# A change to a kernel

A Trainium2 kernel in raw Bass. Each change is traced through the code before it is run; then its result is given, and at the end why.

## The inputs

From the reference program:

~~~python
kernel_name = 'mk_decoder_postln_d4_seqx_r8_01f4f5'
~~~

The reference program's inputs, by name, type and shape:

~~~text
x: float32 [16, 128, 128]
ctx_1024: float32 [16, 128, 128]
mask_BxS2_bk1: bool [16, 128]
mask_BxS2_bk0: bool [16, 128]
L0_attn_Wq: float32 [128, 1024]
L0_attn_bq: float32 [1024]
L0_attn_Wkv: float32 [128, 256]
L0_attn_bkv: float32 [256]
L0_attn_Wo: float32 [1024, 128]
L0_xattn_Wq: float32 [128, 128]
L0_xattn_bq: float32 [128]
L0_xattn_Wk: float32 [128, 128]
L0_xattn_bk: float32 [128]
L0_xattn_Wv: float32 [128, 128]
L0_xattn_bv: float32 [128]
L0_xattn_Wo: float32 [128, 128]
L0_xattn_bo: float32 [128]
L0_ffn_router_w: float32 [8, 128]
L0_ffn_gate_w: float32 [8, 128, 256]
L0_ffn_gate_b: float32 [8, 256]
L0_ffn_up_w: float32 [8, 128, 256]
L0_ffn_up_b: float32 [8, 256]
L0_ffn_down_w: float32 [8, 256, 128]
L0_ffn_down_b: float32 [8, 128]
L1_attn_qkv_w: float32 [128, 384]
L1_attn_qkv_b: float32 [384]
L1_attn_proj_w: float32 [128, 128]
L1_attn_proj_b: float32 [128]
L1_attn_rel_bias: float32 [127, 16]
L1_xattn_Wq: float32 [128, 128]
L1_xattn_bq: float32 [128]
L1_xattn_Wk: float32 [128, 128]
L1_xattn_bk: float32 [128]
L1_xattn_Wv: float32 [128, 128]
L1_xattn_bv: float32 [128]
L1_xattn_Wo: float32 [128, 128]
L1_xattn_bo: float32 [128]
L1_ffn_We: float32 [8, 128, 128]
L1_ffn_be: float32 [8, 128]
L1_ffn_Wg: float32 [128, 8]
L1_ffn_bg: float32 [8]
L2_attn_W_Q: float32 [128, 128]
L2_attn_W_K: float32 [128, 128]
L2_attn_W_V: float32 [128, 128]
L2_attn_W_O: float32 [128, 128]
L2_xattn_Wq: float32 [128, 1024]
L2_xattn_Wkv: float32 [128, 2048]
L2_xattn_Wo: float32 [1024, 128]
L2_xattn_bo: float32 [128]
L2_ffn_w_gate: float32 [384, 128]
L2_ffn_w_up: float32 [384, 128]
L2_ffn_w_down: float32 [128, 384]
L3_attn_Wq: float32 [128, 128]
L3_attn_Wk: float32 [128, 128]
L3_attn_Wv: float32 [128, 128]
L3_attn_Wo: float32 [128, 128]
L3_xattn_g1: float32 [128]
L3_xattn_b1: float32 [128]
L3_xattn_g2: float32 [128]
L3_xattn_b2: float32 [128]
L3_xattn_Wq: float32 [128, 1024]
L3_xattn_Wkv: float32 [128, 2048]
L3_xattn_Wout: float32 [1024, 128]
L3_ffn_ln_gamma: float32 [128]
L3_ffn_ln_beta: float32 [128]
L3_ffn_fc1_q: int32 [128, 512]
L3_ffn_fc1_scales: float32 [1, 512]
L3_ffn_fc1_bias: float32 [512]
L3_ffn_fc2_q: int32 [512, 128]
L3_ffn_fc2_scales: float32 [4, 128]
L3_ffn_fc2_bias: float32 [128]
~~~

## The kernel

This version passes the check below. Parts that the changes do not touch are left out, as marked.

~~~python
from contextlib import ExitStack
import numpy as np
import concourse.bass as bass
from concourse import mybir
F32 = mybir.dt.float32
BF16 = mybir.dt.bfloat16
I32 = mybir.dt.int32
U8 = mybir.dt.uint8
ALU = mybir.AluOpType
ACT = mybir.ActivationFunctionType
AX = mybir.AxisListType
B, S, D = 16, 128, 128
G = 4
NIT = B // G
P = 128
EPS = 1e-5
NEG = -1e30
# ... lines 18 to 32 stand in the diff
UNITS = {"mqa": 2, "h8": 4, "h8r": 4, "moe": 8, "lin": 2, "h64c": 4, "h64m": 8, "ffn": 2}
SOFTMAX = ("mqa", "h8", "h8r", "h64m", "h64c")
STAGES = {
    "scores": tuple(UNITS),
    "negmax": ("mqa", "h8", "h8r", "h64m"),
    "clip": ("h64c",),
# ... lines 39 to 43 left out
    "pt_act": ("h64m",),
    "pt_dve": ("mqa", "h8", "h8r", "h64c"),
    "acc": ("moe", "lin", "ffn"),
# ... lines 47 to 51 left out
LOOP_A = [
    Layer("L0_attn", "mqa", mask="causal"),
    Layer("L0_xattn", "h8", mask="causal", ctx=True, bias=True, out_bias=True),
    Layer("L0_ffn", "moe"),
    Layer("L1_attn", "h8", mask="relpos", bias=True, out_bias=True),
    Layer("L1_xattn", "h8", ctx=True, bias=True, out_bias=True),
    Layer("L1_ffn", "lin"),
    Layer("L2_attn", "h8r", mask="causal"),
    Layer("L2_xattn", "h64c", ctx=True, out_bias=True),
# ... lines 61 to 63 left out
LOOP_C = [
    Layer("L3_attn", "h8r", mask="causal"),
    Layer("L3_xattn", "h64m", mask="keys"),
    Layer("L3_ffn", "ffn"),
]
class Plan:
    def __init__(self, layers, order=None):
        self.layers = layers
        self.steps = order or [(L, b) for L in range(len(layers)) for b in range(G)]
        self.before = {s: self.steps.index((L - 1, b)) for s, (L, b) in enumerate(self.steps) if L}
        self.units, self.first, self.last = [], [], []
        for s, (L, b) in enumerate(self.steps):
            self.first.append(len(self.units))
# ... lines 77 to 90 stand in the diff
                self.after.setdefault(2 * self.last[s] + half, []).append((what, s))
        self.uses = []
        for n in self.slots():
            for half in (0, 1):
                for what, s in self.after.get(2 * n + half, []):
                    if what == "output" and self.kind(s) in SOFTMAX:
                        self.uses.append((s, "y", "dve"))
                    if what == "turn":
                        self.uses.append((s, "xT", "act"))
            self.uses += self.early.get(n, [])
        normalised = [(half, s) for half in self.after for what, s in self.after[half] if what == "normalise"]
        assert sorted(normalised) == sorted(normalised, key=lambda x: x[1])
        self.at = {(s, name): u for u, (s, name, _) in enumerate(self.uses)}
    def rest(self, s):
        return 3 if self.kind(s) in SOFTMAX and not self.tight(s) else 2
    def tight(self, s):
        return self.kind(s) in ("mqa", "lin") or self.next_kind(s) in ("lin", "ffn")
# ... lines 108 to 118 left out
    def affine_next(self, s):
        return self.next_kind(s) in ("h64m", "ffn")
    def rest(self, s):
        tight = self.kind(s) in ("mqa", "lin") or self.next_kind(s) in ("lin", "ffn")
        if tight or self.kind(s) not in SOFTMAX:
            parts = [("output", 4), ("normalise", 6)]
        else:
            parts = [("output", 7), ("normalise", 9)]
        at = parts[-1][1]
        if self.affine_next(s):
            at += 2
            parts.append(("normalise_again", at))
        if self.next_kind(s):
# ... lines 132 to 138 stand in the diff
    def count(self, stage, n):
        return sum(self.kind(s) in STAGES[stage] for s, _ in self.units[:n + 1])
    def used_by(self, eng, u):
        return sum(e == eng for _, _, e in self.uses[:u + 1])
def heads_view(ap, n):
    return ap.rearrange("p (n k) -> p n k", n=n)
def over(ap, n):
    return ap.unsqueeze(1).to_broadcast([ap.shape[0], n, ap.shape[1]])
def along(ap, n):
    return ap.unsqueeze(2).to_broadcast([ap.shape[0], ap.shape[1], n])
def quantised_ffn(nc, sb, sem, scope, w, w_in, dram, cols, state, state_t, ident, neg_half, banks, q_in, fc1_q, fc2_q):
    NT, FC = B * S, 3
    QMAX = 32767.0
    wq = sb("wq", [P, 9, D], scope=scope)
    wr = sb("wr", [P, 9, D], scope=scope)
    wt = sb("wt", [P, 9, D], scope=scope)
# ... lines 155 to 157 left out
    xq = sb("xq", [P, B, D], scope=scope)
# ... lines 159 to 168 left out
    R = sb("b_r", [P, B, D], scope=scope)
# ... lines 170 to 179 left out
    with nc.Block() as block:
        @block.sync
        def _(sp):
# ... lines 183 to 188 left out
        def _(dve):
# ... lines 190 to 260 left out
            def stats(g):
# ... lines 262 to 264 left out
                dve.tensor_tensor(R[:, sl, :], heads_view(banks[u % 8][:, :], 4), state[:, sl, :], ALU.add).then_inc(down_taken, 1)
# ... lines 266 to 284 left out
        def _(pool):
# ... lines 286 to 299 left out
        def _(pe):
            pe.wait_ge(wq_ready, 1)
            for u in range(N_W):
                for j in range(3):
                    mm = pe.transpose(banks[u][:, j * P:(j + 1) * P], wr[:, 3 * u + j, :], ident)
                mm.then_inc(bank_full, 1)
            for t in range(N_X):
                pe.wait_ge(xq_ready, t + 1)
                for j in range(4):
                    mm = pe.transpose(banks[N_W + t][:, j * P:(j + 1) * P], xq[:, 4 * t + j, :], ident)
# ... lines 310 to 318 left out
            for g in range(4):
                u = N_W + N_X + N_H + g
                for j in range(4):
                    t = 4 * g + j
                    for c in range(FC):
                        mm = pe.matmul(banks[u % 8][:, j * D:(j + 1) * D], hid[:, c, t * S:(t + 1) * S], wt[:, 6 + c, :], start=c == 0, stop=c == FC - 1)
                mm.then_inc(bank_full, 1)
            for g in range(4):
                u = N_W + N_X + N_H + 4 + g
                pe.wait_ge(x_ready, g + 1)
                for j in range(4):
                    mm = pe.transpose(banks[u % 8][:, j * S:(j + 1) * S], state[:, 4 * g + j, :], ident)
                mm.then_inc(bank_full, 1)
        @block.scalar
        def _(act):
            for u in range(N_W):
                act.wait_ge(bank_full, u + 1)
                act.activation(wt[:, 3 * u:3 * u + 3, :], heads_view(banks[u][:, 0:3 * P], 3), ACT.Copy).then_inc(bank_taken, 1)
# ... lines 337 to 357 left out
            for g in range(4):
                u = N_W + N_X + N_H + 4 + g
                act.wait_ge(bank_full, u + 1)
                act.activation(state_t[:, 4 * g:4 * g + 4, :], heads_view(banks[u % 8][:, :], 4), ACT.Copy).then_inc(bank_taken, 1)
def decoder_kernel(nc, dram, out, cols):
    ctx = ExitStack()
    with ctx:
        def sb(name, shape, dt=F32, scope=ctx):
            return scope.enter_context(nc.sbuf_tensor(name, shape, dt))
        def sem(name):
            return ctx.enter_context(nc.semaphore(name))
# ... lines 369 to 389 left out
        score_bank = [ctx.enter_context(nc.psum_tensor(f"score_bank{i}", [P, 512], F32)) for i in range(3)]
# ... lines 391 to 393 left out
        const = sb("const", [P, sum(n for _, n in cols["const"].values())])
        ident = part(const, "const", "ident")
# ... lines 396 to 401 left out
        state = sb("state", [P, B, D])
        def run_loop(tag, plan, w, scope, last_loop, state_t=None):
            X = sb(tag + "x", [P, G, D], scope=scope)
            XT = sb(tag + "xt", [P, G, S], scope=scope)
            XR = sb(tag + "xr", [P, G, D], scope=scope)
            R = sb(tag + "r", [P, G, D], scope=scope)
            st6 = sb(tag + "st6", [P, G, 6], scope=scope)
# ... lines 409 to 415 stand in the diff
            rinv = sb(tag + "rinv", [P, 4, 4], scope=scope)
            OT = sb(tag + "ot", [P, 2, 8, S], scope=scope)
            QK = sb(tag + "qk", [P, 2, 2, S], scope=scope)
            RT2 = sb(tag + "rt", [P, 2, 2, S], scope=scope)
            Qg = sb(tag + "qg", [P, 2, 4, S], scope=scope)
            Km = sb(tag + "km", [P, 2, 4, S], scope=scope)
            Vm = sb(tag + "vm", [P, 2, 4, D], scope=scope)
            Qz = sb(tag + "qz", [P, 2, 8, 2, S], scope=scope)
# ... lines 424 to 430 stand in the diff
                CX = sb(tag + "cx", [P, G, D], scope=scope)
                LH = sb(tag + "lh", [P, G, D], scope=scope)
                st6b = sb(tag + "st6b", [P, G, 6], scope=scope)
                mv2 = sb(tag + "mv2", [P, G, 2], scope=scope)
# ... lines 435 to 438 left out
            else:
                CT = sb(tag + "ct", [P, G, S], scope=scope)
                Q8 = sb(tag + "q8", [P, 3, 8, S], scope=scope)
                K8 = sb(tag + "k8", [P, 3, S], scope=scope)
                V8 = sb(tag + "v8", [P, 3, D], scope=scope)
                mask_u8 = sb(tag + "mask_u8", [P, G, S], U8, scope=scope)
                clip_hi = sb(tag + "clip_hi", [P, G, S], scope=scope)
# ... lines 446 to 456 left out
            with nc.Block() as block:
                @block.vector
                def _(dve):
                    dve.memset(Km[:, :, :, :], 0.0)
                @block.gpsimd
                def _(pool):
# ... lines 463 to 466 left out
            names = [plan.layers[L].name for L, _ in plan.steps]
            def used(eng, s, name):
                u = plan.at[s, name]
# ... lines 470 to 473 left out
            def state_t_ready(eng, s):
                if s not in plan.before:
# ... lines 476 to 479 left out
                else:
                    after_reader(eng, plan.before[s], "xT")
            def state_ready(eng, s):
                if s not in plan.before:
# ... lines 484 to 487 left out
                else:
                    eng.wait_ge(sems["x_ready"], plan.before[s] + 1)
            def weights(eng, s):
                eng.wait_ge(w_in[names[s]], 16)
            def W(s, name):
                return part(w[names[s]], names[s], name)
            def routed(s):
                return sum(plan.kind(t) in ("moe", "lin") for t in range(s + 1))
            def second_of(n):
                s, i, kind, _ = plan.unit(n)
                return value_bank if kind in ("moe", "ffn") and i % 2 else second_bank
            def out_before(n):
                k = 0
                for m in range(min(n, plan.n)):
                    s, i, kind, _ = plan.unit(m)
                    k += kind in ("mqa", "h64c", "h64m") or (kind in ("h8", "h8r") and i == 3)
                return k
            with nc.Block() as block:
                @block.sync
                def _(sp):
# ... lines 508 to 520 left out
                def _(pe):
                    def open_use(s, name):
                        u = plan.at[s, name]
# ... lines 524 to 526 left out
                    def project(s, name):
# ... lines 528 to 531 left out
                        if name not in ("gateT", "biases") and kind != "h64m":
                            state_t_ready(pe, s)
                        kv = XT
                        if plan.layer(s).ctx and name != "q0" and name != "q1":
                            pe.wait_ge(sems["ctx_in"], 16)
                            kv = CT
                        xt = XT[:, b, :]
                        if kind == "mqa" and name != "kv":
                            for j in range(4):
                                h = 4 * int(name[1]) + j
                                mm = pe.matmul(bank[:, j * S:(j + 1) * S], W(s, "Wq")[:, h * P:(h + 1) * P], xt, start=True, stop=True)
# ... lines 543 to 545 left out
                        elif name == "qk":
                            pe.matmul(bank[:, 0:S], W(s, "Wq"), xt, start=True, stop=True)
                            mm = pe.matmul(bank[:, S:2 * S], W(s, "Wk"), kv[:, b, :], start=True, stop=True)
                            if kind == "h8r":
                                pe.matmul(bank[:, 2 * S:3 * S], W(s, "Wq_turned"), xt, start=True, stop=True)
                                mm = pe.matmul(bank[:, 3 * S:4 * S], W(s, "Wk_turned"), xt, start=True, stop=True)
                        elif name == "v":
                            mm = pe.matmul(bank[:, 0:D], kv[:, b, :], W(s, "Wv"), start=True, stop=True)
                        elif name == "router":
                            mm = pe.matmul(bank[:, 0:64], xt, W(s, "Wr"), start=True, stop=True)
                        elif name == "gateT":
                            pe.wait_ge(sems["route_ready"], routed(s))
                            mm = pe.transpose(bank[0:NE, 0:P], gatew[:, b, :], ident)
                        elif name == "biases":
                            after_reader(pe, s, "gateT")
                            mm = pe.matmul(bank[:, 0:D], gatewT[:, b, :], W(s, "be")[0:NE, :], start=True, stop=True)
                        elif kind == "h64c":
                            half = int(name[1])
                            for j in range(4):
                                c = 4 * half + j
                                to = bank[:, j * S:(j + 1) * S]
                                if name[0] == "q":
                                    mm = pe.matmul(to, W(s, "Wq")[:, c * P:(c + 1) * P], xt, start=True, stop=True)
                                if name[0] == "k":
                                    mm = pe.matmul(to, W(s, "Wk")[:, c * P:(c + 1) * P], CT[:, b, :], start=True, stop=True)
                            if name[0] == "v":
                                mm = pe.matmul(bank[:, :], CT[:, b, :], W(s, "Wv")[:, half * 512:(half + 1) * 512], start=True, stop=True)
                        else:
                            if name == "c":
                                pe.wait_ge(sems["ctx_norm"], 1)
                            else:
                                after_reader(pe, s, "c")
                                after_reader(pe, plan.before[s], "xT")
                                i = int(name[1])
                            if name == "c":
                                mm = pe.transpose(bank[:, 0:S], CX[:, b, :], ident)
                            elif name[0] == "q":
                                for j in range(4):
                                    c = 4 * i + j
                                    mm = pe.matmul(bank[:, j * S:(j + 1) * S], W(s, "Wq")[:, c * P:(c + 1) * P], KV[:, b, 1, :], start=True, stop=True)
                            elif name[0] == "k":
                                for j in range(2):
                                    c = 2 * i + j
                                    mm = pe.matmul(bank[:, j * 256:(j + 1) * 256], W(s, "Wk")[:, c * P:(c + 1) * P],
                                                   KV[:, b, :, :].rearrange("p a k -> p (a k)"), start=True, stop=True)
                            else:
                                mm = pe.matmul(bank[:, :], KV[:, b, i // 2, :], W(s, "Wv")[:, (i % 2) * 512:(i % 2 + 1) * 512], start=True, stop=True)
                        mm.then_inc(sems["proj_ready"], 1)
                    def scores(n):
                        s, i, kind, b = plan.unit(n)
                        bank = score_bank[n % 3]
                        if n >= 3:
                            k3 = plan.unit(n - 3)[2]
                            done = {"moe": ("gate_done", "gate"), "lin": ("acc_done", "acc"), "ffn": ("silu_done", "silu"),
                                    "h64c": ("clip_done", "clip")}.get(k3, ("exp_done", "exp"))
                            pe.wait_ge(sems[done[0]], plan.count(done[1], n - 3))
                        if i == 0:
                            if kind in SOFTMAX:
                                for name, _, _ in EARLY[kind]:
                                    if name[0] != "v":
                                        after_reader(pe, s, name)
                            if kind in ("moe", "lin"):
# ... lines 608 to 610 left out
                            if kind in ("h8", "h8r"):
                                pe.wait_ge(sems["masked"], (1 + sum(plan.kind(t) in ("h8", "h8r") for t in range(s))))
                            if kind == "h64m" and b == 0:
# ... lines 614 to 623 left out
                        elif mask == "relpos":
                            pe.matmul(bank[:, :], ident, W(s, "relpos")[:, i * 512:(i + 1) * 512], start=True, stop=False)
                        if kind == "mqa":
                            for j in range(4):
                                mm = pe.matmul(bank[:, j * S:(j + 1) * S], Q8[:, plan.ring(s, 3), 4 * i + j, :], K8[:, plan.ring(s, 3), :], start=False, stop=j == 3)
                        elif kind in ("h8", "h8r"):
                            mm = pe.matmul(bank[:, :], Qg[:, plan.ring(s, 2), i, :], Km[:, plan.ring(s, 2), :, :].rearrange("p j k -> p (j k)"), start=mask is None, stop=True)
                        elif kind == "h64c":
                            for j in range(4):
                                mm = pe.matmul(bank[:, j * S:(j + 1) * S], Qz[:, plan.ring(s, 2), 2 * i + j // 2, j % 2, :], K64[:, plan.ring(s, 2), 2 * i + j // 2, :], start=True, stop=True)
                        elif kind == "h64m":
                            for j in range(2):
                                mm = pe.matmul(bank[:, j * 256:(j + 1) * 256], Qz[:, plan.ring(s, 2), i, j, :], K64[:, plan.ring(s, 2), i, :], start=False, stop=j == 1)
                        elif kind == "moe":
                            for j in range(4):
                                c = (2 * i + j % 2) * P
                                mm = pe.matmul(bank[:, j * S:(j + 1) * S], W(s, "gate_w" if j < 2 else "up_w")[:, c:c + P], XT[:, b, :], start=True, stop=True)
                        elif kind == "lin":
                            mm = pe.matmul(bank[:, :], XT[:, b, :], W(s, "We")[:, i * 512:(i + 1) * 512], start=True, stop=True)
# ... lines 643 to 647 left out
                    def second(n):
                        s, i, kind, b = plan.unit(n)
# ... lines 650 to 652 left out
                        before = [k for k in range(n) if plan.unit(k)[2] in STAGES["second"] and second_of(k) is bank]
                        if before:
                            kb = plan.unit(before[-1])[2]
                            stage = "acc" if kb in ("moe", "ffn") else "pt_act" if kb in STAGES["pt_act"] else "pt_dve"
                            pe.wait_ge(sems["acc_done" if stage == "acc" else stage], plan.count(stage, before[-1]))
                        if bank is value_bank and out_before(n):
                            pe.wait_ge(sems["out_taken"], out_before(n))
# ... lines 660 to 675 stand in the diff
                        if kind not in SOFTMAX:
                            return
                        stage = "pt_act" if kind in STAGES["pt_act"] else "pt_dve"
                        if i == 0:
                            for name, _, _ in EARLY[kind]:
# ... lines 681 to 690 left out
                        if kind == "mqa":
                            mm = pe.matmul(value_bank[:, :], V8[:, plan.ring(s, 3), :], pt, start=True, stop=True)
                        elif kind in ("h8", "h8r"):
                            for j in range(4):
                                mm = pe.matmul(value_bank[32 * j:32 * j + 32, 0:S], Vm[:, plan.ring(s, 2), i, 32 * j:32 * j + 32], pt[:, j * S:(j + 1) * S], start=i == 0, stop=i == 3)
                        elif kind == "h64c":
# ... lines 697 to 707 left out
                    def output(s):
                        bank = open_use(s, "y")
                        pe.wait_ge(sems["out_taken"], out_before(plan.last[s] + 1))
                        chunks = 1 if plan.kind(s) in ("h8", "h8r") else 8
                        for c in range(chunks):
                            mm = pe.matmul(bank[:, 0:D], OT[:, plan.ring(s, 2), c, :], W(s, "Wo")[:, c * D:(c + 1) * D], start=c == 0, stop=c == chunks - 1)
                        mm.then_inc(sems["proj_ready"], 1)
                    def turn(s):
                        b = plan.steps[s][1]
                        bank = open_use(s, "xT")
                        if plan.affine_next(s):
                            pe.wait_ge(sems["norm2_ready"], 1 + sum(plan.affine_next(t) for t in range(s)))
                            mm = pe.transpose(bank[:, 0:S], LH[:, b, :], ident)
                        else:
                            pe.wait_ge(sems["x_ready"], s + 1)
                            mm = pe.transpose(bank[:, 0:S], X[:, b, :], ident)
                        mm.then_inc(sems["proj_ready"], 1)
                    def after(half):
                        for what, s in plan.after.get(half, []):
                            if what == "output" and plan.kind(s) in SOFTMAX:
                                output(s)
                            if what == "turn":
# ... lines 730 to 737 stand in the diff
                            values(n - 1)
                        after(2 * n + 1)
                        for s, name, _ in plan.early.get(n, []):
                            project(s, name)
                @block.scalar
                def _(act):
                    def take(s, name):
                        kind, b = plan.kind(s), plan.steps[s][1]
                        u = plan.at[s, name]
                        bank = proj_bank[u % N_PROJ]
                        act.wait_ge(sems["proj_ready"], u + 1)
                        if name == "qk":
                            if b == 0:
                                weights(act, s)
                            act.activation(QK[:, plan.ring(s, 2), 0, :], bank[:, 0:S], ACT.Identity, bias=W(s, "bq"))
                            for j in range(4):
                                rows = slice(32 * j, 32 * j + 32)
                                op = act.activation(Km[rows, plan.ring(s, 2), j, :], bank[rows, S:2 * S], ACT.Identity, bias=W(s, "bk")[rows, :])
# ... lines 756 to 762 left out
                        elif name[0] == "q":
                            half = int(name[1])
                            for j in range(2):
                                op = act.activation(Qz[64 * j:64 * j + 64, plan.ring(s, 2), 4 * half:4 * half + 4, j, :],
                                                    heads_view(bank[64 * j:64 * j + 64, :], 4), ACT.Copy, scale=0.125)
# ... lines 768 to 770 left out
                        else:
                            to = plan.next_kind(s)
                            if to == "h64m":
# ... lines 774 to 785 left out
                    def front(n):
                        s, i, kind, b = plan.unit(n)
                        if kind in SOFTMAX:
                            heads, width = (2, 256) if kind == "h64m" else (4, S)
                            if kind == "h64c":
                                act.wait_ge(sems["clip_done"], plan.count("clip", n))
# ... lines 792 to 798 stand in the diff
                                    op = act.activation(p, score_bank[n % 3][:, j * width:(j + 1) * width], ACT.Exp,
                                                        bias=negmax[:, n % 4, j:j + 1], accum_out=rsum[:, n % 4, j:j + 1])
                            op.then_inc(sems["exp_done"], 1)
                        elif kind == "moe":
                            if i == 0 and b == 0:
                                weights(act, s)
                            act.wait_ge(sems["scores_ready"], n + 1)
                            for j in range(2):
                                op = act.activation(HS[:, n % 3, j, :], score_bank[n % 3][:, j * S:(j + 1) * S], ACT.Silu,
                                                    bias=W(s, "gate_b")[:, 2 * i + j:2 * i + j + 1])
                            op.then_inc(sems["silu_done"], 1)
# ... lines 810 to 816 stand in the diff
                        kind = plan.unit(n)[2]
                        if kind in STAGES["pt_act"]:
                            act.wait_ge(sems["second_ready"], plan.count("second", n))
                            m = plan.count("second", n) - 1
                            act.activation(PT[:, n % 2, :], second_of(n)[:, :], ACT.Copy).then_inc(sems["pt_act"], 1)
                    def outs(n):
                        s, i, kind, b = plan.unit(n)
                        if kind in ("h8", "h8r") and i < 3 or kind not in SOFTMAX:
                            return
                        act.wait_ge(sems["values_ready"], plan.count("values", n))
                        if kind == "mqa":
                            if i == 0 and b == 0:
                                weights(act, s)
                            op = act.activation(OT[:, plan.ring(s, 2), 4 * i:4 * i + 4, :], heads_view(value_bank[:, :], 4), ACT.Identity, bias=W(s, "bkv")[:, 1:2])
                        elif kind == "h8" and plan.layer(s).bias:
                            op = act.activation(OT[:, plan.ring(s, 2), 0, :], value_bank[:, 0:S], ACT.Identity, bias=W(s, "bv"))
                        elif kind == "h8r":
                            op = act.activation(OT[:, plan.ring(s, 2), 0, :], value_bank[:, 0:S], ACT.Copy)
                        elif kind == "h64c":
                            op = act.activation(OT[:, plan.ring(s, 2), 2 * i:2 * i + 2, :], heads_view(value_bank[:, 0:2 * S], 2), ACT.Copy)
# ... lines 837 to 843 left out
                    def after(half):
                        for what, s in plan.after.get(half, []):
                            if what == "turn":
                                take(s, "xT")
                    if last_loop:
# ... lines 849 to 856 stand in the diff
                            outs(n - 1)
                        after(2 * n + 1)
                        for s, name, eng in plan.early.get(n, []):
                            if eng == "act":
# ... lines 861 to 864 left out
                def _(dve):
# ... lines 866 to 870 left out
                    def take(s, name):
                        kind, b = plan.kind(s), plan.steps[s][1]
                        u = plan.at[s, name]
                        bank = proj_bank[u % N_PROJ]
                        dve.wait_ge(sems["proj_ready"], u + 1)
                        if kind == "mqa" and name != "kv":
                            half = int(name[1])
                            op = dve.tensor_tensor(Q8[:, plan.ring(s, 3), 4 * half:4 * half + 4, :], heads_view(bank[:, :], 4), qpe[:, 4 * half:4 * half + 4, :], ALU.add)
                        elif kind == "mqa":
                            dve.scalar_tensor_tensor(K8[:, plan.ring(s, 3), :], bank[:, 0:S], D ** -0.5, kpe[:, :], ALU.mult, ALU.add)
                            op = dve.tensor_copy(V8[:, plan.ring(s, 3), :], bank[:, S:2 * S])
                        elif name == "qk":
                            if b == 0:
                                weights(dve, s)
                            dve.tensor_tensor(QK[:, plan.ring(s, 2), :, :], heads_view(bank[:, 0:2 * S], 2), over(W(s, "cos"), 2), ALU.mult)
                            op = dve.tensor_tensor(RT2[:, plan.ring(s, 2), :, :], heads_view(bank[:, 2 * S:4 * S], 2), over(W(s, "sin"), 2), ALU.mult)
                        elif name == "v":
                            op = dve.tensor_tensor(Vm[:, plan.ring(s, 2), :, :], over(bank[:, 0:D], 4), value_pick, ALU.mult)
                        elif name == "router":
                            if b == 0:
                                weights(dve, s)
                            if kind == "lin":
                                op = dve.tensor_tensor(lg[:, b, :], bank[:, 0:NE], W(s, "bg"), ALU.add)
                            else:
                                op = dve.tensor_copy(lg[:, b, :], bank[:, 0:NE])
                        elif name == "biases":
                            state_ready(dve, s)
                            op = dve.tensor_tensor(R[:, b, :], bank[:, 0:D], X[:, b, :], ALU.add)
                        elif name[0] == "k":
                            i = int(name[1])
                            n = 4 if kind == "h64c" else 2
                            op = dve.tensor_copy(K64[:, plan.ring(s, 2), n * i:n * i + n, :], heads_view(bank[:, :], n))
# ... lines 903 to 906 left out
                        if name == "qk":
# ... lines 908 to 915 left out
                    def rank_experts(s):
                        b = plan.steps[s][1]
                        mine, other = along(lg[:, b, :], NE), over(lg[:, b, :], NE)
# ... lines 919 to 931 left out
                    def front(n):
                        s, i, kind, b = plan.unit(n)
                        bank = score_bank[n % 3]
                        if kind in STAGES["negmax"]:
                            heads = 2 if kind == "h64m" else 4
                            dve.wait_ge(sems["scores_ready"], n + 1)
                            dve.tensor_reduce(negmax[:, n % 4, 0:heads], heads_view(bank[:, :], heads), axis=AX.X, op=ALU.max, negate=True).then_inc(sems["negmax_ready"], 1)
                        elif kind == "h64c":
# ... lines 940 to 951 stand in the diff
                        s, i, kind, b = plan.unit(n)
                        if kind in SOFTMAX:
                            heads = 2 if kind == "h64m" else 4
                            dve.wait_ge(sems["exp_done"], plan.count("exp", n))
                            dve.reciprocal(rinv[:, n % 4, 0:heads], rsum[:, n % 4, 0:heads]).then_inc(sems["rsum_ready"], 1)
                    def back(n):
                        s, i, kind, b = plan.unit(n)
                        if kind in STAGES["pt_dve"]:
                            m = plan.count("second", n) - 1
                            dve.wait_ge(sems["second_ready"], m + 1)
                            dve.tensor_copy(PT[:, n % 2, :], second_of(n)[:, :]).then_inc(sems["pt_dve"], 1)
                        elif kind in STAGES["acc"]:
                            k = plan.count("acc", n)
                            if i == 0 and kind == "ffn":
                                dve.wait_ge(sems["acc_start"], 1 + sum(plan.kind(t) == "ffn" for t in range(s)))
                            elif i == 0:
                                after_reader(dve, s, "biases")
                            else:
                                dve.wait_ge(sems["acc_done"], k - 1)
                            if kind == "lin":
                                dve.wait_ge(sems["scores_ready"], n + 1)
                                for j in range(4):
                                    e = 4 * i + j
                                    op = dve.scalar_tensor_tensor(R[:, b, :], score_bank[n % 3][:, j * D:(j + 1) * D], gatew[:, b, e:e + 1], R[:, b, :], ALU.mult, ALU.add)
                                    if j < 3:
                                        link(op)
                            else:
                                m = plan.count("second", n) - 1
                                dve.wait_ge(sems["second_ready"], m + 1)
                                by = gatew[:, b, i:i + 1] if kind == "moe" else 0.5
                                op = dve.scalar_tensor_tensor(R[:, b, :], second_of(n)[:, 0:D], by, R[:, b, :], ALU.mult, ALU.add)
                            op.then_inc(sems["acc_done"], 1)
                    def add_and_stats(s):
                        b, kind = plan.steps[s][1], plan.kind(s)
                        if kind in SOFTMAX:
                            u = plan.at[s, "y"]
# ... lines 988 to 992 left out
                            dve.tensor_tensor(R[:, b, :], proj_bank[u % N_PROJ][:, 0:D], (XR if plan.layer(s).out_bias else X)[:, b, :], ALU.add).then_inc(sems["proj_by_dve"], 1)
                            after_reader(dve, s, "y")
                        else:
                            dve.wait_ge(sems["acc_done"], plan.count("acc", plan.last[s]))
# ... lines 997 to 1015 left out
                    def after(half):
                        for what, s in plan.after.get(half, []):
# ... lines 1018 to 1042 left out
                    else:
                        dve.wait_ge(sems["mask_in"], 16)
                        dve.tensor_scalar(clip_hi[:, :, :], mask_u8[:, :, :], 10.0, -5.0, ALU.mult, ALU.add).then_inc(sems["keymask_ready"], 1)
                    for n in plan.slots():
# ... lines 1047 to 1057 stand in the diff
                            if eng == "dve":
                                take(s, name)
                        for s in plan.choice.get(n, []):
                            rank_experts(s)
                @block.gpsimd
                def _(pool):
# ... lines 1064 to 1068 left out
                    def spread(s):
                        if plan.kind(s) == "h8r":
                            pool.wait_ge(sems["rope_ready"], 1 + sum(plan.kind(t) == "h8r" for t in range(s)))
                        else:
                            after_reader(pool, s, "qk")
                        pool.tensor_tensor(Qg[:, plan.ring(s, 2), :, :], over(QK[:, plan.ring(s, 2), 0, :], 4), along(head_scale, S), ALU.mult).then_inc(sems["masked"], 1)
                    def residual(s):
# ... lines 1076 to 1079 left out
                        pool.tensor_tensor(XR[:, b, :], X[:, b, :], W(s, "bo"), ALU.add).then_inc(sems["resid_ready"], 1)
# ... lines 1081 to 1083 left out
                        link(pool.tensor_tensor(R[:, b, :], X[:, b, :], half_b2[:, :], ALU.add))
                        pool.tensor_tensor(R[:, b, :], R[:, b, :], X[:, b, :], ALU.add).then_inc(sems["acc_start"], 1)
                    def probabilities(n):
                        s, i, kind, b = plan.unit(n)
# ... lines 1088 to 1094 stand in the diff
                            b = plan.steps[s][1]
                            if what == "output":
                                pool.wait_ge(sems["var_ready"], s + 1)
                                pool.tensor_tensor(rstd[:, b:b + 1], ve[:, b:b + 1], neg_half[:, 0:1], ALU.pow).then_inc(sems["rstd_ready"], 1)
                            if what == "normalise" and plan.affine_next(s):
                                pool.wait_ge(sems["stat2_ready"], 1 + sum(plan.affine_next(t) for t in range(s)))
                                pool.tensor_tensor(rstd2[:, b:b + 1], ve2[:, b:b + 1], neg_half[:, 0:1], ALU.pow).then_inc(sems["rstd2_ready"], 1)
                    if last_loop:
                        pool.wait_ge(sems["ctx_stats"], 1)
                        pool.tensor_tensor(rstd2[:, :], ve2[:, :], neg_half[:, :], ALU.pow).then_inc(sems["ctx_rstd"], 1)
# ... lines 1105 to 1121 stand in the diff
        with ExitStack() as scope:
            w = {}
            for layer in LOOP_A:
                w[layer.name] = sb("w_" + layer.name, [P, sum(n for _, n in cols[layer.name].values())], scope=scope)
            qpe = sb("qpe", [P, 8, S], scope=scope)
            kpe = sb("kpe", [P, S], scope=scope)
            with nc.Block() as block:
                @block.sync
                def _(sp):
# ... lines 1131 to 1134 left out
                def _(dve):
                    dve.wait_ge(w_in["const"], 16)
                    dve.tensor_copy(ident_b[:, :], ident)
                    dve.tensor_copy(causal_b[:, :, :], over(part(const, "const", "causal"), 4))
                @block.gpsimd
                def _(pool):
# ... lines 1141 to 1144 left out
                    pool.tensor_tensor(qpe[:, :, :], over(pe_t, 8), along(part(w["L0_attn"], "L0_attn", "bq"), S), ALU.add)
                    pool.tensor_scalar(kpe[:, :], pe_t, part(w["L0_attn"], "L0_attn", "bkv")[:, 0:1], D ** -0.5, ALU.add, ALU.mult)
            run_loop("a_", Plan(LOOP_A, ORDER_A), w, scope, False)
        with ExitStack() as scope:
            w = {}
            for layer in LOOP_C:
                w[layer.name] = sb("w_" + layer.name, [P, sum(n for _, n in cols[layer.name].values())], scope=scope)
# ... lines 1152 to 1155 left out
            fc2 = sb("fc2", [P, 4, D], scope=scope)
            half_b2 = sb("half_b2", [P, D], scope=scope)
            state_t = sb("state_t", [P, B, S], scope=scope)
            with ExitStack() as own:
                quantised_ffn(nc, sb, sem, own, w, w_in, dram, cols, state, state_t, ident, neg_half,
                              score_bank + [second_bank, value_bank] + proj_bank, q_in, fc1_q, fc2_q)
            with nc.Block() as block:
                @block.vector
                def _(dve):
# ... lines 1165 to 1168 left out
                    dve.scalar_tensor_tensor(fc2[:, :, :].rearrange("p c d -> p (c d)"), fc2_q[:, :], -128.0, part(ffn, "L3_ffn", "fc2_s"), ALU.add, ALU.mult)
# ... lines 1170 to 1182 left out
def constants():
# ... lines 1184 to 1191 left out
    ang = pos * np.exp(f(-np.log(10000.0)) * np.arange(0, D, 2, dtype=f) / f(D))[None, :]
    pe = np.zeros((S, D), f)
    pe[:, 0::2], pe[:, 1::2] = np.sin(ang), np.cos(ang)
    return [("ident", np.eye(P, dtype=f)), ("group", group), ("vpick", vpick), ("lower", lower), ("causal", causal), ("pe", pe.T)]
def laid_out(i):
# ... lines 1197 to 1216 left out
    for n in ("L0_xattn", "L1_xattn"):
        packs[n] = [(k, i[f"{n}_{k}"]) for k in ("Wq", "Wk", "Wv", "Wo")] + [(k, column(i[f"{n}_{k}"])) for k in ("bq", "bk", "bv")] + [("bo", row(i[f"{n}_bo"]))]
    packs["L0_ffn"] = [("Wr", padded(i["L0_ffn_router_w"].T, 64)),
                       ("gate_w", i["L0_ffn_gate_w"].transpose(1, 0, 2).reshape(P, -1)), ("up_w", i["L0_ffn_up_w"].transpose(1, 0, 2).reshape(P, -1)),
                       ("down_w", chunks(i["L0_ffn_down_w"].reshape(-1, D))),
                       ("gate_b", column(i["L0_ffn_gate_b"].reshape(-1))), ("up_b", column(i["L0_ffn_up_b"].reshape(-1))), ("be", rows_below(i["L0_ffn_down_b"]))]
    qkv, qkv_b = i["L1_attn_qkv_w"], i["L1_attn_qkv_b"]
    packs["L1_attn"] = [("Wq", qkv[:, 0:D]), ("Wk", qkv[:, D:2 * D]), ("Wv", qkv[:, 2 * D:]), ("Wo", i["L1_attn_proj_w"]),
                        ("bq", column(qkv_b[0:D])), ("bk", column(qkv_b[D:2 * D])), ("bv", column(qkv_b[2 * D:])), ("bo", row(i["L1_attn_proj_b"])),
                        ("relpos", relpos.reshape(P, 4, 4, S).transpose(0, 2, 1, 3).reshape(P, -1))]
    packs["L1_ffn"] = [("Wr", padded(i["L1_ffn_Wg"], 64)), ("We", i["L1_ffn_We"].transpose(1, 0, 2).reshape(P, -1)), ("be", rows_below(i["L1_ffn_be"])), ("bg", row(i["L1_ffn_bg"]))]
    for n, turned, q, c, s in (("L2_attn", turn2, "W_", cos2, sin2), ("L3_attn", turn3, "W", cos3, sin3)):
        wq, wk, wv, wo = (i[f"{n}_{q}{k}"].T for k in (("Q", "K", "V", "O") if q == "W_" else ("q", "k", "v", "o")))
# ... lines 1230 to 1267 left out
~~~

## The check

Each version is built for the chip and then run in the instruction-level simulator with its race detector on. The run must end, and the outputs must be finite and agree with the reference within bounds. A version can fail by a data race, a semaphore race, a deadlock, NaN or inf, wrong values, a read of memory that it has not written, or a refusal by the build. The simulator fills memory that was never written with NaN and refuses most reads of bytes that still belong to an earlier tile.

## Change 1, to the kernel above

~~~diff
--- before.py
+++ after.py
@@ -18,15 +18,16 @@
 MAGIC = 1.5 * 2.0 ** 23
 NE = 8
 N_PROJ = 3
+AHEAD = 3
 WINDOW = 64
 EARLY = {
-    "mqa": [("q0", 4, "dve"), ("q1", 4, "dve"), ("kv", 4, "dve")],
-    "h8": [("qk", 6, "act"), ("v", 4, "dve")],
-    "h8r": [("qk", 6, "dve"), ("v", 4, "dve")],
+    "mqa": [("q0", 5, "dve"), ("q1", 5, "dve"), ("kv", 4, "dve")],
+    "h8": [("qk", 7, "act"), ("v", 4, "dve")],
+    "h8r": [("qk", 7, "dve"), ("v", 4, "dve")],
     "moe": [("router", 24, "dve"), ("gateT", 6, "act"), ("biases", 5, "dve")],
     "lin": [("router", 24, "dve"), ("gateT", 6, "act"), ("biases", 5, "dve")],
-    "h64c": [("q0", 6, "act"), ("q1", 6, "act"), ("k0", 5, "dve"), ("k1", 5, "dve"), ("v0", 4, "act"), ("v1", 4, "dve")],
-    "h64m": [("c", 9, "act"), ("q0", 8, "act"), ("q1", 8, "act"), ("k0", 7, "dve"), ("k1", 7, "dve"), ("k2", 6, "dve"), ("k3", 6, "dve"),
+    "h64c": [("q0", 7, "act"), ("q1", 7, "act"), ("k0", 6, "dve"), ("k1", 6, "dve"), ("v0", 4, "act"), ("v1", 4, "dve")],
+    "h64m": [("c", 10, "act"), ("q0", 9, "act"), ("q1", 9, "act"), ("k0", 8, "dve"), ("k1", 8, "dve"), ("k2", 7, "dve"), ("k3", 7, "dve"),
              ("v0", 5, "act"), ("v1", 5, "dve"), ("v2", 4, "act"), ("v3", 4, "dve")],
     "ffn": [],
 }
@@ -77,14 +78,18 @@
             self.units += [(s, i) for i in range(UNITS[layers[L].kind])]
             self.last.append(len(self.units) - 1)
         self.n = len(self.units)
+        self.spread = {}
         self.choice = {}
         self.early, self.after = {}, {}
         for s in range(len(self.steps)):
             for name, ahead, eng in EARLY[self.kind(s)]:
-                made = self.last[self.before[s]] + dict(self.rest(self.before[s]))["turn"] // 2 if s in self.before else -6
+                made = self.last[self.before[s]] + dict(self.rest(self.before[s]))["turn"] // 2 if s in self.before else -8
                 if name in ("gateT", "biases"):
                     made += 2 + (name == "biases")
                 self.early.setdefault(max(self.first[s] - ahead, made), []).append((s, name, eng))
+                if name == "qk":
+                    at = max(self.first[s] - ahead, made)
+                    self.spread.setdefault(max(at, min(at + 1, self.first[s] - AHEAD - 1)), []).append(s)
                 if name == "gateT":
                     self.choice.setdefault(max(self.first[s] - ahead, made) - 2, []).append(s)
             for what, half in self.rest(s):
@@ -132,7 +137,7 @@
             parts.append(("turn", at if tight else at + 2))
         return parts
     def slots(self):
-        return range(-6, self.n + 7)
+        return range(-10, self.n + 7)
     def unit(self, n):
         s, i = self.units[n]
         return s, i, self.kind(s), self.steps[s][1]
@@ -409,7 +414,7 @@
             mv = sb(tag + "mv", [P, G, 2], scope=scope)
             ve = sb(tag + "ve", [P, G], scope=scope)
             rstd = sb(tag + "rstd", [P, G], scope=scope)
-            Pb = sb(tag + "probs", [P, 3, 512], scope=scope)
+            Pb = sb(tag + "probs", [P, 4, 512], scope=scope)
             PT = sb(tag + "probs_t", [P, 2, 512], scope=scope)
             negmax = sb(tag + "negmax", [P, 4, 4], scope=scope)
             rsum = sb(tag + "rsum", [P, 4, 4], scope=scope)
@@ -424,7 +429,7 @@
             nkeys = 2 * S if last_loop else S
             K64 = sb(tag + "k64", [P, 2, 8, nkeys], scope=scope)
             V64 = sb(tag + "v64", [P, 2, nkeys // S, 1024], scope=scope)
-            H = sb(tag + "h", [P, 3, 2, S], scope=scope)
+            H = sb(tag + "h", [P, 4, 2, S], scope=scope)
             HS = sb(tag + "hs", [P, 3, 2, S], scope=scope)
             if last_loop:
                 KV = sb(tag + "kv", [P, G, 2, S], scope=scope)
@@ -660,16 +665,16 @@
                         if kind in SOFTMAX:
                             pe.wait_ge(sems["norm_done"], plan.count("norm", n))
                             for j in range(4):
-                                mm = pe.transpose(bank[:, j * S:(j + 1) * S], Pb[:, n % 3, j * S:(j + 1) * S], ident)
+                                mm = pe.transpose(bank[:, j * S:(j + 1) * S], Pb[:, n % 4, j * S:(j + 1) * S], ident)
                         elif kind == "moe":
                             pe.wait_ge(sems["gate_done"], plan.count("gate", n))
                             for j in range(2):
                                 c = (2 * i + j) * D
-                                mm = pe.matmul(bank[:, 0:D], H[:, n % 3, j, :], W(s, "down_w")[:, c:c + D], start=j == 0, stop=j == 1)
+                                mm = pe.matmul(bank[:, 0:D], H[:, n % 4, j, :], W(s, "down_w")[:, c:c + D], start=j == 0, stop=j == 1)
                         else:
                             pe.wait_ge(sems["silu_done"], plan.count("silu", n))
                             for j in range(2):
-                                mm = pe.matmul(bank[:, 0:D], H[:, n % 3, j, :], fc2[:, 2 * i + j, :], start=j == 0, stop=j == 1)
+                                mm = pe.matmul(bank[:, 0:D], H[:, n % 4, j, :], fc2[:, 2 * i + j, :], start=j == 0, stop=j == 1)
                         mm.then_inc(sems["second_ready"], 1)
                     def values(n):
                         s, i, kind, b = plan.unit(n)
@@ -730,8 +735,8 @@
                                 turn(s)
                     for n in plan.slots():
                         after(2 * n)
-                        if 0 <= n + 2 < plan.n:
-                            scores(n + 2)
+                        if 0 <= n + AHEAD < plan.n:
+                            scores(n + AHEAD)
                         if 0 <= n < plan.n:
                             second(n)
                         if 0 <= n - 1 < plan.n:
@@ -792,7 +797,7 @@
                             else:
                                 act.wait_ge(sems["negmax_ready"], plan.count("negmax", n))
                             for j in range(heads):
-                                p = Pb[:, n % 3, j * width:(j + 1) * width]
+                                p = Pb[:, n % 4, j * width:(j + 1) * width]
                                 if kind == "h64c":
                                     op = act.activation(p, p, ACT.Exp, accum_out=rsum[:, n % 4, j:j + 1])
                                 else:
@@ -810,7 +815,7 @@
                         elif kind == "ffn":
                             act.wait_ge(sems["scores_ready"], n + 1)
                             for j in range(2):
-                                op = act.activation(H[:, n % 3, j, :], score_bank[n % 3][:, j * S:(j + 1) * S], ACT.Silu,
+                                op = act.activation(H[:, n % 4, j, :], score_bank[n % 3][:, j * S:(j + 1) * S], ACT.Silu,
                                                     bias=W(s, "fc1_b")[:, 2 * i + j:2 * i + j + 1])
                             op.then_inc(sems["silu_done"], 1)
                     def turned(n):
@@ -849,8 +854,8 @@
                         act.activation(XT[:, :, :], state_t[:, bass.ds(it * G, G), :], ACT.Copy).then_inc(sems["state_in_act"], 1)
                     for n in plan.slots():
                         after(2 * n)
-                        if 0 <= n + 2 < plan.n:
-                            front(n + 2)
+                        if 0 <= n + AHEAD < plan.n:
+                            front(n + AHEAD)
                         if 0 <= n < plan.n:
                             turned(n)
                         if 0 <= n - 1 < plan.n:
@@ -940,12 +945,12 @@
                             if i == 0 and b == 0:
                                 dve.wait_ge(sems["keymask_ready"], 1)
                             dve.wait_ge(sems["scores_ready"], n + 1)
-                            dve.scalar_tensor_tensor(heads_view(Pb[:, n % 3, :], 4), heads_view(bank[:, :], 4), -5.0, over(clip_hi[:, b, :], 4),
+                            dve.scalar_tensor_tensor(heads_view(Pb[:, n % 4, :], 4), heads_view(bank[:, :], 4), -5.0, over(clip_hi[:, b, :], 4),
                                                      ALU.max, ALU.min).then_inc(sems["clip_done"], 1)
                         elif kind == "moe":
                             dve.wait_ge(sems["silu_done"], plan.count("silu", n))
                             for j in range(2):
-                                op = dve.scalar_tensor_tensor(H[:, n % 3, j, :], bank[:, (2 + j) * S:(3 + j) * S], W(s, "up_b")[:, 2 * i + j:2 * i + j + 1],
+                                op = dve.scalar_tensor_tensor(H[:, n % 4, j, :], bank[:, (2 + j) * S:(3 + j) * S], W(s, "up_b")[:, 2 * i + j:2 * i + j + 1],
                                                               HS[:, n % 3, j, :], ALU.add, ALU.mult)
                             op.then_inc(sems["gate_done"], 1)
                     def inverse(n):
@@ -1047,11 +1052,13 @@
                         for s in plan.choice.get(n - 1, []):
                             choose(s)
                         after(2 * n)
-                        if 0 <= n + 2 < plan.n:
-                            front(n + 2)
-                        if 0 <= n + 1 < plan.n:
-                            inverse(n + 1)
-                        if 0 <= n < plan.n:
+                        if 0 <= n < plan.n and plan.unit(n)[2] == "lin":
+                            back(n)
+                        if 0 <= n + AHEAD < plan.n:
+                            front(n + AHEAD)
+                        if 0 <= n + AHEAD - 1 < plan.n:
+                            inverse(n + AHEAD - 1)
+                        if 0 <= n < plan.n and plan.unit(n)[2] != "lin":
                             back(n)
                         after(2 * n + 1)
                         for s, name, eng in plan.early.get(n, []):
@@ -1088,7 +1095,7 @@
                         if kind in SOFTMAX:
                             heads = 2 if kind == "h64m" else 4
                             pool.wait_ge(sems["rsum_ready"], plan.count("norm", n))
-                            p = heads_view(Pb[:, n % 3, :], heads)
+                            p = heads_view(Pb[:, n % 4, :], heads)
                             pool.tensor_tensor(p, p, along(rinv[:, n % 4, 0:heads], 512 // heads), ALU.mult).then_inc(sems["norm_done"], 1)
                     def after(half):
                         for what, s in plan.after.get(half, []):
@@ -1105,17 +1112,16 @@
                     for n in plan.slots():
                         after(2 * n)
                         for s in range(len(plan.steps)):
-                            if plan.first[s] - 2 == n:
+                            if plan.first[s] - AHEAD == n:
                                 if plan.layer(s).out_bias:
                                     residual(s)
                                 if plan.kind(s) == "ffn":
                                     start_sum(s)
-                        if 0 <= n + 1 < plan.n:
-                            probabilities(n + 1)
+                        if 0 <= n + AHEAD - 1 < plan.n:
+                            probabilities(n + AHEAD - 1)
                         after(2 * n + 1)
-                        for s, name, _ in plan.early.get(n - 1, []):
-                            if name == "qk":
-                                spread(s)
+                        for s in plan.spread.get(n, []):
+                            spread(s)
             nc.all_engine_barrier(sems_to_clear=body_range)
             iters.__exit__(None, None, None)
         a_names = ["const"] + [layer.name for layer in LOOP_A]
~~~

### Trace

1. Hunks in order.
   - `AHEAD = 3`, and larger leads in `EARLY` (mqa q0/q1 5, qk 7, h64c q 7 and k 6, h64m c 10 down to k2/k3 7).
   - `Plan`: new dict `spread`; the first-layer `made` goes from -6 to -8.
   - `slots()` starts at -10.
   - `Pb` and `H` grow from 3 to 4 slots, with every index `n % 4`.
   - PE `scores`, ACT `front` and DVE `front` run at n+3. DVE `inverse` and Pool `probabilities` run at n+2.
   - DVE `back` for `lin` moves ahead of `front`.
   - Pool residual and `start_sum` move to slot first-3, and `spread` follows `plan.spread`.

2. Renames. `Pb` is indexed in PE `second`, ACT `front`, DVE `front` (h64c) and Pool `probabilities`; all four become `n % 4`. `H` is written by ACT (ffn) and DVE (moe) and read twice in `second`; all four become `n % 4`. No `n % 3` is printed on either buffer, while `HS` and `score_bank` keep 3 slots.

3. Score banks: can `scores(n+3)` overwrite unit n? `scores` waits on unit n-3 through `done`. At slot 0, `scores(3)` writes bank 0 and waits for unit 0's exp, clip, gate or silu, which is produced by the fronts of slot -3. For `lin` it waits `acc_done` of unit 0, which is `back(0)` in DVE slot 0. With the old order, `front(3)` would wait for `scores(3)` while `scores(3)` waited for `back(0)` behind it. The new line `if 0 <= n < plan.n and plan.unit(n)[2] == "lin": back(n)` stands before `front`, so that cycle does not form. Its gate weights come from `choose`, earlier in the slot or in earlier slots, and `after_reader(dve, s, "biases")` still precedes the first add.

4. `Pb` reuse: unit 7 overwrites slot 3, last read by `second(3)`. `scores(7)` is issued in PE slot 4, after `second(3)` in slot 3. ACT and DVE write only after `scores_ready` of unit 7. The Trainium skill states that matmuls complete in program order, so that read is finished. The margin is exactly one slot, and it holds.

5. `H` reuse: for moe, DVE writes `H[7 % 4]` in its slot 4, after `back(3)` in slot 3 waited `second_ready`. For ffn, ACT waits `scores_ready` of unit 7, behind `second(3)` on PE. `HS` at `n % 3` is guarded because `scores(n)` waits `gate_done` of n-3, whose DVE instruction is the reader.

6. `negmax`, `rsum` and `rinv` stay at 4 slots. `negmax` of unit 7 follows `scores(7)`, which waits exp of unit 4, after exp 3 on ACT's FIFO. `rsum` of unit 7 is written after `negmax_ready` or `clip_done` of 7, which DVE issues after `inverse(3)` of slot 1. `rinv` of 7 is written after `exp_done` of 7, hence after `scores(7)`, hence after `second(3)`, which waited `norm_done` of 3; Pool has read the old `rinv`. All closed.

7. Do larger leads break the rings? Take consecutive h8 steps, ring 2. Step s-2 ends at unit first-5, whose `scores` is in PE slot first-8. The qk projection is at first-7, so `proj_ready` puts the writes of `Km` and `Qg` after those reads. For `Vm` the projection stays at first-4, after `values(first-5)` in the same slot. mqa with ring 3 also ends at unit first-5, with scores at first-8 and q at first-5. h64c has the same margins. The body of `ring` is left out.

8. Deadlock through `made`: `scores(first)` is now in PE slot first-3, so the early projections that it waits for must be in slot first-4 or earlier. In the default order of loop C, the h8r turn half is 13, so step 4 has made = 3+6 = 9 and first = 16, with scores at 13. For ffn step 11, before = 7, last = 47, turn half 8 gives half-slot 102, slot 51 in `after(2 * n)`; `scores(54)` is in slot 51 after that call. ACT's take and DVE's second normalise also sit in `after(102)`, and Pool's `rstd2` is in slot 50. It closes with no slack.

9. Loop A uses `ORDER_A`, which is left out. For moe and lin, `back(first)` already needs biases (slot made+3) by first-1, so made is at most first-4. For mqa to h8 in layer order: last = 1, turn half 6, made = 4, first = 8, so qk is at 4 = first-4. lin to h8r has the same gap of 7 units. The spread becomes max(4, min(5, 4)) = 4, so Pool does it at the end of slot 4, before PE's `scores(8)` in slot 5. The clamp covers precisely this case. An interleaved order with made = first-3 on an attention step would hang, but no printed line shows one.

10. First-layer starts: qk of step 0 is at max(-7, -8) = -7, spread at -6, `scores(0)` at -3. mqa has q at -5 and kv at -4. All lie inside range(-10, ...). `masked` increments stay in step order here because first and made rise together.

11. Pool at first-3: `residual` needs X of the previous layer, normalised by DVE at slot first-4 at the latest in the tight case (half 6 after last). DVE needs only Pool's `rstd` of slot first-5, so no cycle forms. `start_sum` of step 11 is in slot 51, with its X normalised in DVE slot 50, which needs no later Pool slot. Their wait lines are left out. `XR[b]` was last read by the sum of an earlier `out_bias` layer, if any, before X was renewed.

12. Projection banks: `uses` is recomputed from the same dictionaries that PE, ACT and DVE walk, so `proj_ready` numbering follows. At slot 9 of loop C, PE runs c, q0, q1, k0 to k3 through three banks. ACT and DVE reach their takes because everything earlier in their slot 9 depends on PE work issued before them. No hang.

13. Space: `Pb` adds 2048 bytes and `H` adds 1024 bytes per partition. The full total cannot be formed, since a loop A layer and several buffers are left out. A partial sum of printed tensors and weights is large, roughly 200 KiB against the roughly 208 KiB the Trainium skill gives as usable. That leaves some risk of a refusal, not a finding.

14. Weighing: no certain fault. The riskiest new access is the lin score bank rewritten three units ahead, closed by `acc_done` and the moved `back(n)`; next is qk at first-4, closed by the clamped spread. What remains is the unseen order and the space margin. The forecast is a pass.

Verdict before the run: it passes the check (chance of passing: 79 in 100).

### Result

The version passed the check.

## Why change 1 passed

A near version failed with a data race:

~~~text
RaceCondition: Single-core race (core 0)
WRITE(a_v8) without proper synchronization with prior op READ(a_v8) which is PE instruction #84, but this WRITE is only synchronized with PE instructions through #74.
Prior Instruction I-267 :  PE Matmult wait:S[body_out_taken]>=1 out=[dt.float32@value_bank_set:[[512, 128], [1, 512]]] in=[dt.float32@a_probs_t_set+512:[[1024, 128], [1, 512]], dt.float32@a_v8_set:[[384, 128], [1, 128]]] start_tensor_calc=True stop_tensor_calc=True tile_size=(128, 128) tile_position=(0, 0)  update:S[body_values_ready]++1
[cut]
~~~

From that version to this one:

~~~diff
--- before.py
+++ after.py
@@ -22,5 +22,5 @@
 WINDOW = 64
 EARLY = {
-    "mqa": [("q0", 5, "dve"), ("q1", 5, "dve"), ("kv", 5, "dve")],
+    "mqa": [("q0", 5, "dve"), ("q1", 5, "dve"), ("kv", 4, "dve")],
     "h8": [("qk", 7, "act"), ("v", 4, "dve")],
     "h8r": [("qk", 7, "dve"), ("v", 4, "dve")],
~~~

One of the tightest places is the `V8` ring, whose last reader runs late. PE's `values(n - 1)` runs in slot n, and mqa's `values` reads `V8[:, plan.ring(s, 3), :]`. If four mqa steps run in a row, the step three earlier ends at unit first-5, so that read is in slot first-4. `project` runs at the end of each slot. With `("kv", 4, "dve")` the projection therefore follows the read on PE, and `dve.wait_ge(sems["proj_ready"], u + 1)` covers the read before DVE overwrites `V8`. The Trainium skill states that matmuls complete in program order.

In the near version kv has lead 5. The projection then comes in slot first-5, one slot before the read. The message fits: I-267 reads `a_v8_set` with no offset (slot 0) and `a_probs_t_set+512` (odd unit), and waits `body_out_taken` >= 1, which is `values(1)` of step 0. It is PE #84, while the write is ordered only through #74. The writer is likely `dve.tensor_copy(V8[:, plan.ring(s, 3), :], ...)` of step 3, with first = 6: the kv projection moves from slot 2 to slot 1. q0 and q1 may have lead 5, because `Q8` is read by `scores`, in slot first-8. The rule comes from the code and the message.

On a chip. No chip run of this version is shown, and a pass in the simulator leaves that open.

The trace in hindsight. The forecast was right. Step 7 came nearest to deciding the case: it tested the rings and closed `Vm` by "after `values(first-5)` in the same slot". For mqa it tested only "q at first-5" and left out kv and `V8`, the place where the near version raced; the same same-slot argument closes it. Step 8's slots recount: made 9, scores at 13, and half-slot 102 in slot 51. Steps 7, 9, 11, 12 and 13 rested partly on left-out lines: `ring`, `ORDER_A`, some wait lines and the space total; the trace does not show the sum behind "roughly 200 KiB". The pass settles for the checker that `ORDER_A` causes no hang, that the space suffices and that the unseen waits hold.

To carry over. When projections are issued earlier into a ring of buffers, compare each buffer's new write slot with its own last reader. Here mqa's values operand, `V8`, is read by `values`, four slots after `scores` reads the query and key of the same unit, so it cannot take the same extra lead.
